# A change to a kernel

A Trainium2 kernel in Tile. Each change is traced through the code before it is run; then its result is given, and at the end why.

## The inputs

The reference program's inputs, by name, type and shape:

~~~text
x: float32 [625, 1024]
src: int32 [20000]
dst: int32 [20000]
edge_type_2: int32 [20000]
L0_gnn_ln_weight: float32 [1024]
L0_gnn_W_rel: float32 [2, 1024, 286]
L0_gnn_W_root: float32 [1024, 286]
L0_gnn_conv_bias: float32 [286]
L0_gnn_wo_weight: float32 [286, 1024]
L0_ffn_rW: float32 [1024, 8]
L0_ffn_rb: float32 [8]
L0_ffn_W1: float32 [8, 1024, 256]
L0_ffn_b1: float32 [8, 256]
L0_ffn_W2: float32 [8, 256, 1024]
L0_ffn_b2: float32 [8, 1024]
L0_ffn_sW1: float32 [2, 1024, 256]
L0_ffn_sb1: float32 [2, 256]
L0_ffn_sW2: float32 [2, 256, 1024]
L0_ffn_sb2: float32 [2, 1024]
~~~

## The kernel

This version passes the check below.

~~~python
from contextlib import ExitStack
import concourse.bass as bass
import concourse.tile as tile
from concourse import mybir
from concourse._compat import with_exitstack
from concourse.masks import make_identity
F32 = mybir.dt.float32
F32R = mybir.dt.float32r
F16 = mybir.dt.float16
I32 = mybir.dt.int32
AF = mybir.ActivationFunctionType
ALU = mybir.AluOpType
AX = mybir.AxisListType
N = 625
NP = 626
D = 1024
E = 20000
R = 2
F = 286
FP = 288
H = 256
NE = 8
NS = 2
TP = 125
NT = N // TP
KD = D // 128
HK = H // 128
LN_EPS = 1e-5
T5_EPS = 1e-6
EP = 125
EC = E // EP
ER = EC // 2
SH = 313
SPLIT = 2048.0
ROUND = 1.5 * 2.0**23
CB = 8
NB = EC // CB
WIN = 63
BASE_STEP = 31
BASE_0 = -14
DVE_BLOCKS = ()
EARLY = 12
KEYS = R * N
DK = R * TP
RANKS = (1, 5, 2, 6, 3, 7, 4, 0)
CAPS = (2, 1, 2, 1, 2, 1, 2, 3)
CT0 = [sum(CAPS[:k]) for k in range(NE + 1)]
T0 = CT0[NE]
LATE = 128 * CT0[NE - 1]
XT = 5
NTILE = T0 + XT
UNITS = []
for _k in range(NE):
    for _a in range(0, CAPS[_k], 2):
        UNITS.append((_k, CT0[_k] + _a, min(2, CAPS[_k] - _a)))
FM = F - 256
ST = 96
def block_base(b):
    return BASE_STEP * b + BASE_0
@with_exitstack
def gnn_ffn_kernel(
    ctx: ExitStack,
    tc: tile.TileContext,
    x: bass.AP,
    src: bass.AP,
    dst: bass.AP,
    edge_type: bass.AP,
    ln_w: bass.AP,
    W_rel: bass.AP,
    W_root: bass.AP,
    conv_bias: bass.AP,
    wo: bass.AP,
    rW: bass.AP,
    rb: bass.AP,
    W1: bass.AP,
    b1: bass.AP,
    W2: bass.AP,
    b2: bass.AP,
    sW1: bass.AP,
    sb1: bass.AP,
    sW2: bass.AP,
    sb2: bass.AP,
    out: bass.AP,
):
    nc = tc.nc
    const = ctx.enter_context(tc.tile_pool(name="const", bufs=1))
    small = ctx.enter_context(tc.tile_pool(name="small", bufs=3))
    mem = ctx.enter_context(tc.tile_pool(name="mem", bufs=1))
    dram = ctx.enter_context(tc.tile_pool(name="dram", bufs=1, space=bass.MemoryType.DRAM))
    psum = ctx.enter_context(tc.tile_pool(name="psum", bufs=1, space=bass.MemoryType.PSUM))
    gnn = ExitStack()
    gmem = gnn.enter_context(tc.tile_pool(name="gmem", bufs=1))
    early = ExitStack()
    emem = early.enter_context(tc.tile_pool(name="emem", bufs=1))
    proj = ExitStack()
    pmem = proj.enter_context(tc.tile_pool(name="pmem", bufs=1, side="right"))
    def ps(tag, name):
        return psum.tile([128, 512], F32, tag=tag, name=name, bufs={"mm": 3, "ct": 3, "cb": 2}[tag])
    def column_pair(name):
        return [mem.tile([128, KD, NP], F32R, tag=f"col{i}", name=f"{name}{i}") for i in range(2)]
    def row_tile(shape, dtype, name):
        return mem.tile(shape, dtype, tag="row", name=name, bufs=5)
    def pair_tile(shape, dtype, name):
        return mem.tile(shape, dtype, tag="pair", name=name, bufs=2)
    def bcast_rows(v, parts):
        return bass.AP(tensor=v.tensor, offset=v.offset, ap=[[0, parts], [1, v.shape[0]]])
    def mm3(o, a, b, start, stop):
        nc.tensor.matmul(o, a[0], b[0], start=start, stop=False)
        nc.tensor.matmul(o, a[0], b[1], start=False, stop=False)
        nc.tensor.matmul(o, a[1], b[0], start=False, stop=stop)
    def low_part(lo, value, hi):
        nc.vector.tensor_tensor(lo, value, hi.bitcast(F32), op=ALU.subtract)
    xh = mem.tile([TP, NT, D], F32, name="xh")
    root = gmem.tile([TP, NT, 256 + ST], F32, name="root")
    lnw = root.rearrange("p t f -> p (t f)")[:, :D]
    wraw = {}
    def load_x(*tiles):
        for t in tiles:
            nc.sync.dma_start(xh[:, t, :], x[t * TP : (t + 1) * TP, :])
    def load_wg(r):
        v = (W_rel[r] if r < R else W_root).rearrange("(q k) f -> q k f", k=KD)
        if r < R:
            w = pair_tile([128, KD, F], F32, f"wgr_{r}")
            wraw[r] = [w[:, : KD // 2], w[:, KD // 2 :]]
        else:
            wraw[r] = [row_tile([128, KD // 2, F], F32, f"wgr_{r}_{i}") for i in range(2)]
        for i in range(2):
            nc.sync.dma_start(wraw[r][i], v[:, i * KD // 2 : (i + 1) * KD // 2])
    load_x(0)
    nc.scalar.dma_start(lnw, bcast_rows(ln_w, TP))
    load_wg(0)
    load_x(1, 2)
    hns = {0: row_tile([TP, KD, 128], F32, "hn_0")}
    ei = row_tile([ER, 3, 2, EP], I32, "ei")
    for i, v in enumerate((dst, edge_type, src)):
        nc.sync.dma_start(ei[:, i], v.rearrange("(h r p) -> r h p", h=2, p=EP))
    load_x(3, 4)
    load_wg(1)
    iota = const.tile([128, SH + 1], F16, name="iota")
    nc.gpsimd.iota(iota, pattern=[[1, SH + 1]], base=0, channel_multiplier=0,
                   allow_small_or_imprecise_dtypes=True)
    ident = const.tile([128, 128], F32, name="ident")
    make_identity(nc, ident)
    steps = const.tile([128, 2, 128], F16, name="steps")
    nc.vector.tensor_sub(steps[:, 1, :127], ident[:, 1:], ident[:, :127])
    nc.vector.tensor_scalar(steps[:, 0, :127], steps[:, 1, :127], 0.5, None, op0=ALU.mult)
    ones16 = const.tile([TP, 128], F16, name="ones16")
    nc.gpsimd.memset(ones16, 1.0)
    blk = const.tile([ER, 2], I32, name="blk")
    nc.gpsimd.iota(blk, pattern=[[ER, 2]], base=0, channel_multiplier=1)
    base2 = const.tile([ER, 2], F32, name="base2")
    nc.vector.tensor_scalar(blk, blk, 3, None, op0=ALU.arith_shift_right)
    nc.vector.tensor_scalar(base2, blk, 2.0 * BASE_STEP, 2.0 * BASE_0 - 0.5, op0=ALU.mult, op1=ALU.add)
    eT = emem.tile([EP, 3, EC], F32, name="eT")
    nkey, srcm, sval = eT[:, 0], eT[:, 1], eT[:, 2]
    def edges():
        ef = row_tile([ER, 3, 2, EP], F32, "ef")
        tmp = emem.tile([ER, 2, EP], F32, name="etmp")
        nc.vector.scalar_tensor_tensor(ef[:, 0], ei[:, 0], 2.0, ei[:, 1], op0=ALU.mult, op1=ALU.add)
        nc.vector.scalar_tensor_tensor(tmp, ei[:, 1], -1.0, ei[:, 1], op0=ALU.add, op1=ALU.mult)
        nc.vector.tensor_scalar(tmp, tmp, 0.0, 8192.0, op0=ALU.not_equal, op1=ALU.mult)
        nc.vector.tensor_add(ef[:, 0], ef[:, 0], tmp)
        for h in range(2):
            nc.vector.tensor_scalar(ef[:, 0, h], ef[:, 0, h], -1.0, base2[:, h : h + 1], op0=ALU.mult, op1=ALU.add)
        nc.vector.tensor_scalar(tmp, ei[:, 2], SH - 0.5, None, op0=ALU.is_gt)
        nc.vector.scalar_tensor_tensor(ef[:, 1], tmp, -float(SH), ei[:, 2], op0=ALU.mult, op1=ALU.add)
        nc.vector.tensor_scalar(ef[:, 2], tmp, SPLIT - 1.0, 1.0, op0=ALU.mult, op1=ALU.add)
        p = ps("mm", "p_edges")
        pv = p[:EP, : 3 * EC].rearrange("p (q h r) -> p q h r", q=3, h=2)
        for q in range(3):
            for h in range(2):
                nc.tensor.transpose(pv[:, q, h, :], ef[:, q, h, :], ident[:ER, :ER])
        nc.vector.tensor_copy(eT, p[:EP, : 3 * EC].rearrange("p (q c) -> p q c", q=3))
    ok = const.tile([TP, 1], F32, name="ok")
    n_far = const.tile([1, 1], I32, name="n_far")
    def outside():
        far = emem.tile([EP, EC + 1], F32, name="far")
        nc.vector.tensor_scalar(far[:, :EC], nkey, float(WIN), None, op0=ALU.add)
        nc.vector.tensor_mul(far[:, :EC], far[:, :EC], far[:, :EC])
        nc.vector.tensor_scalar(far[:, :EC], far[:, :EC], float(WIN) ** 2, None, op0=ALU.is_gt)
        nc.vector.tensor_reduce(far[:, EC:], far[:, :EC], axis=AX.X, op=ALU.add)
        far16 = emem.tile([EP, 1], F16, name="far16")
        nc.vector.tensor_copy(far16, far[:, EC:])
        p = ps("mm", "p_far")
        nc.tensor.matmul(p[:TP, :1], ones16[:, :TP], far16, start=True, stop=True)
        nc.vector.tensor_copy(n_far, p[:1, :1])
        nc.vector.tensor_scalar(ok, p[:TP, :1], 0.5, None, op0=ALU.is_lt)
    cb = emem.tile([TP, F], F32, name="cb")
    nc.scalar.dma_start(cb, bcast_rows(conv_bias, TP))
    rb_t = const.tile([TP, NE], F32, name="rb_t")
    nc.scalar.dma_start(rb_t, bcast_rows(rb, TP))
    rw_t = emem.tile([128, KD, NE], F32, name="rw_t")
    nc.scalar.dma_start(rw_t, rW.rearrange("(q k) e -> q k e", k=KD))
    NB1 = NS + NE
    vec = emem.tile([NB1, H], F32, name="vec")
    nc.scalar.dma_start(vec[:NS], sb1)
    nc.scalar.dma_start(vec[NS:], b1)
    def rsqrt(a, name):
        n = a.shape[-1]
        c = small.tile([TP, 3, 2 * NT], F32, tag="rsq", name=name)
        r, q, o = (c[:, i, :n] for i in range(3))
        nc.scalar.activation(r, a, AF.Ln)
        nc.scalar.activation(r, r, AF.Exp, scale=-0.5)
        nc.vector.tensor_mul(q, r, a)
        nc.vector.tensor_mul(q, q, r)
        nc.vector.tensor_scalar(q, q, -0.5, 1.5, op0=ALU.mult, op1=ALU.add)
        nc.vector.tensor_mul(o, r, q)
        return o
    def stats(row, mv, name):
        st = small.tile([TP, 2, 6], F32, tag="st", name=name + "s")
        for s in range(2):
            nc.vector.bn_stats(st[:, s, :], row[:, s * 512 : (s + 1) * 512])
        nc.vector.bn_aggr(mv, st.rearrange("p a b -> p (a b)"))
    def grouped(row):
        return row.rearrange("p (q k) -> p k q", k=KD)
    mvs = small.tile([TP, NT, 2], F32, name="mvs", bufs=1)
    rows = small.tile([TP, 3, NT], F32, name="rows", bufs=1)
    rstd, one, shift = (rows[:, i] for i in range(3))
    def center(t):
        stats(xh[:, t, :], mvs[:, t], f"ln1_{t}")
        if t not in hns:
            hns[t] = row_tile([TP, KD, 128], F32, f"hn_{t}")
        nc.vector.scalar_tensor_tensor(hns[t], grouped(xh[:, t, :]), mvs[:, t, :1], grouped(lnw),
                                       op0=ALU.subtract, op1=ALU.mult)
    def scales(t0, t1):
        n, name = t1 - t0, f"ln1_{t0}"
        mean, var = mvs[:, t0:t1, 0], mvs[:, t0:t1, 1]
        a = small.tile([TP, 2 * NT], F32, tag="nrm", name=name + "a")
        nc.vector.tensor_scalar(a[:, :n], var, 1.0 + T5_EPS, T5_EPS * LN_EPS, op0=ALU.mult, op1=ALU.add)
        nc.vector.tensor_scalar(a[:, n : 2 * n], var, LN_EPS, None, op0=ALU.add)
        r = rsqrt(a[:, : 2 * n], name + "r")
        nc.vector.tensor_copy(rstd[:, t0:t1], r[:, :n])
        nc.vector.tensor_scalar(one[:, t0:t1], r[:, n : 2 * n], 1.0, None, op0=ALU.add)
        nc.vector.scalar_tensor_tensor(shift[:, t0:t1], mean, -1.0, r[:, n : 2 * n], op0=ALU.mult, op1=ALU.mult)
    def to_columns(t, row, col, tags):
        for g in range(2):
            p = ps(tags[g], f"p_t{g}_{t}")
            pv = p[:, : 4 * TP].rearrange("p (k n) -> p k n", k=4)
            for k in range(4):
                nc.tensor.transpose(pv[:, k, :], row[:, 4 * g + k, :], ident[:TP, :TP])
            o = [c[:, 4 * g : 4 * g + 4, t * TP : (t + 1) * TP] for c in col]
            nc.scalar.copy(o[0], pv)
            low_part(o[1], pv, o[0])
    wg = {}
    def split_wg(r):
        hi = pmem.tile([128, KD, F], F32R, tag=f"wgh{r}", name=f"wgh_{r}")
        lo = pmem.tile([128, KD, F], F32R, tag=f"wgl{r}", name=f"wgl_{r}")
        for i in range(2):
            k = slice(i * KD // 2, (i + 1) * KD // 2)
            nc.scalar.copy(hi[:, k], wraw[r][i])
            low_part(lo[:, k], wraw[r][i], hi[:, k])
        wg[r] = (hi, lo)
    def project(m, r):
        p = ps("mm", f"p_proj_{m}_{r}")
        o = p[:TP, :F]
        rng = slice(m * TP, (m + 1) * TP)
        for k in range(KD):
            mm3(o, [c[:, k, rng] for c in nT], [c[:, k, :] for c in wg[r]], k == 0, k == KD - 1)
        scale = rstd[:, m : m + 1]
        if r < R:
            nc.scalar.activation(P[0][:, m, r, :F], o, AF.Copy, scale=scale)
            nc.vector.scalar_tensor_tensor(P[1][:, m, r, :F], o, scale, P[0][:, m, r, :F].bitcast(F32),
                                           op0=ALU.mult, op1=ALU.subtract)
        else:
            nc.scalar.activation(root[:, m, :F], o, AF.Copy, scale=scale)
            nc.gpsimd.tensor_add(root[:, m, :F], root[:, m, :F], cb)
    U = {}
    def count_block(b):
        p = ps("cb", f"p_cnt_{b}")
        for j in range(CB):
            c = b * CB + j
            oh_k = emem.tile([EP, 128], F16, tag="oh_k", name=f"ohk_{c}", bufs=8)
            if b in DVE_BLOCKS:
                nc.vector.tensor_scalar(oh_k, iota[:EP, :128], nkey[:, c : c + 1], 0.0, op0=ALU.add, op1=ALU.is_gt)
            else:
                nc.scalar.activation(oh_k, iota[:EP, :128], AF.Sign, bias=nkey[:, c : c + 1])
            oh_s = emem.tile([EP, SH + 1], F16, tag="oh_s", name=f"ohs_{c}", bufs=8)
            nc.vector.tensor_scalar(oh_s, iota[:EP, : SH + 1], srcm[:, c : c + 1], sval[:, c : c + 1],
                                    op0=ALU.is_equal, op1=ALU.mult)
            nc.tensor.matmul(p[:, : SH + 1], oh_k, oh_s, start=(j == 0), stop=(j == CB - 1))
        u = emem.tile([128, 2 * SH], F16, tag="U", name=f"U_{b}", bufs=5)
        t = emem.tile([128, SH], F32, tag="Ut", name=f"Ut_{b}", bufs=2)
        nc.scalar.activation(t, p[:, :SH], AF.Copy, scale=1.0 / SPLIT, bias=ROUND)
        nc.scalar.activation(u[:, SH:], t, AF.Copy, bias=-ROUND)
        last = nc.vector.scalar_tensor_tensor(u[:, :SH], u[:, SH:], -SPLIT, p[:, :SH], op0=ALU.mult, op1=ALU.add)
        U[b] = u
        return last.ins
    def block_keys(b):
        lo = R * block_base(b)
        return lo, lo + R * WIN
    CT = {}
    def blocks_of(d):
        return [b for b in range(NB) if block_keys(b)[0] < DK * (d + 1) and block_keys(b)[1] > DK * d]
    def source_major(d):
        pc = [ps("ct", f"p_ct_{d}_{i}") for i in range(3)]
        for n, b in enumerate(blocks_of(d)):
            k0, k1 = block_keys(b)
            a, z = max(k0, DK * d), min(k1, DK * (d + 1))
            for m in range(NT):
                at = 256 * (m % 2) + a - DK * d
                nc.tensor.matmul(pc[m // 2][:TP, at : at + z - a], U[b][:, m * TP : (m + 1) * TP],
                                 steps[:, int(b in DVE_BLOCKS), a - k0 : z - k0], start=(n == 0 and m % 2 == 0),
                                 stop=(b == blocks_of(d)[-1]), skip_group_check=True)
        ct = row_tile([TP, NT, R, TP], F32R, f"ct_{d}")
        for i in range(3):
            w = 2 if i < 2 else 1
            pv = pc[i][:TP].rearrange("p (m c) -> p m c", m=2)[:, :w, :DK].rearrange(
                "p m (n r) -> p m r n", r=R)
            nc.scalar.activation(ct[:, 2 * i : 2 * i + w], pv, AF.Copy, scale=ok)
        CT[d] = ct
    def means(d, r, p):
        o = root[:, d, :F]
        inv = small.tile([TP, 2], F32, tag="inv", name=f"inv_{d}_{r}")
        nc.vector.tensor_scalar(inv[:, 0:1], p[:TP, F : F + 1], 1.0, None, op0=ALU.max)
        nc.vector.reciprocal(inv[:, 1:2], inv[:, 0:1])
        nc.vector.scalar_tensor_tensor(o, p[:TP, :F], inv[:, 1:2], o, op0=ALU.mult, op1=ALU.add)
    def aggregate(d):
        for r in range(R):
            p = ps("mm", f"p_agg_{d}_{r}")
            for m in range(NT):
                for i in range(2):
                    nc.tensor.matmul(p[:TP, :FP], CT[d][:, m, r, :], P[i][:, m, r, :],
                                     start=(m == 0 and i == 0), stop=(m == NT - 1 and i == 1))
            means(d, r, p)
    def stack3(row, at, n, name):
        hi = small.tile([TP, 32], F32R, tag="hi3", name=name)
        v = row[:, at : at + n]
        nc.vector.tensor_copy(hi[:, :n], v)
        low = row[:, at + 64 : at + 64 + n]
        nc.vector.tensor_sub(low, v, hi[:, :n].bitcast(F32))
        nc.vector.tensor_copy(row[:, at : at + 64].rearrange("p (a b) -> p a b", a=2)[:, :, :n],
                              hi[:, :n].bitcast(F32)[:, None, :].to_broadcast([TP, 2, n]))
    def elu(d):
        z = root[:, d, :F]
        e = gmem.tile([TP, F], F32, tag="elu", name=f"elu_{d}", bufs=2)
        nc.vector.tensor_scalar(e, z, 0.0, None, op0=ALU.min)
        nc.scalar.activation(e, e, AF.Exp)
        nc.vector.scalar_tensor_tensor(z, e, -1.0, z, op0=ALU.add, op1=ALU.max)
        stack3(root[:, d, :], 256, FM + 1, f"elhi_{d}")
    def general():
        cols = [mem.tile([128, KD * NP], F32, tag=f"col{i}", name=f"gen{i}") for i in range(2)]
        C32 = [cols[0][:TP, m * KEYS : (m + 1) * KEYS] for m in range(NT - 1)] + [cols[1][:TP, :KEYS]]
        P32 = cols[1][:TP, KEYS : KEYS + NT * R * FP].rearrange("p (m r f) -> p m r f", m=NT, r=R)
        aux = pmem.tile([TP, 2 * EC], F32, tag="wgh0", name="gen_aux")
        srcf, gkey = aux[:, :EC], aux[:, EC:]
        giota = pmem.tile([TP, KEYS], F16, tag="wgh1", name="giota")
        step = 418
        goh = pmem.tile([EP, 2, N + 1 + step], F16, tag="wgh2", name="goh")
        nc.gpsimd.iota(giota, pattern=[[1, KEYS]], base=0, channel_multiplier=0,
                       allow_small_or_imprecise_dtypes=True)
        nc.vector.tensor_scalar(srcf, sval, 1.5, float(SH), op0=ALU.is_gt, op1=ALU.mult)
        nc.vector.tensor_add(srcf, srcf, srcm)
        for b in range(NB):
            cs = slice(b * CB, (b + 1) * CB)
            nc.vector.tensor_scalar(gkey[:, cs], nkey[:, cs], -1.0, float(R * block_base(b)) - 0.5,
                                    op0=ALU.mult, op1=ALU.add)
        nc.vector.tensor_tensor(P32, P[0].bitcast(F32), P[1].bitcast(F32), op=ALU.add)
        for c0 in range(0, KEYS, step):
            cn = min(step, KEYS - c0)
            accs = [ps("ct", f"g_{c0}_{m}") if m < 3 else ps("cb", f"g_{c0}_{m}") for m in range(NT)]
            for c in range(EC):
                oh_s, oh_k = goh[:, c % 2, :N], goh[:, c % 2, N + 1 :]
                nc.vector.tensor_scalar(oh_s, giota[:EP, :N], srcf[:, c : c + 1], None, op0=ALU.is_equal)
                nc.vector.tensor_scalar(oh_k[:, :cn], giota[:EP, c0 : c0 + cn], gkey[:, c : c + 1], None,
                                        op0=ALU.is_equal)
                for m in range(NT):
                    nc.tensor.matmul(accs[m][:TP, :cn], oh_s[:, m * TP : (m + 1) * TP], oh_k[:, :cn],
                                     start=(c == 0), stop=(c == EC - 1))
            for m in range(NT):
                nc.vector.tensor_copy(C32[m][:, c0 : c0 + cn], accs[m][:TP, :cn])
        for d in range(NT):
            for r in range(R):
                p = ps("mm", f"g_agg_{d}_{r}")
                for m in range(NT):
                    lhs = C32[m][:, d * DK : (d + 1) * DK].rearrange("p (n r) -> p r n", r=R)[:, r, :]
                    nc.tensor.matmul(p[:TP, :FP], lhs, P32[:, m, r, :], start=(m == 0), stop=(m == NT - 1))
                means(d, r, p)
    bT = const.tile([128, HK, NB1], F32, name="bT")
    def transpose_b1():
        p = ps("mm", "p_vec")
        for t in range(HK):
            nc.tensor.transpose(p[:, t * NB1 : (t + 1) * NB1], vec[:, t * 128 : (t + 1) * 128],
                                ident[:NB1, :NB1])
        nc.vector.tensor_copy(bT, p[:, : HK * NB1].rearrange("p (t e) -> p t e", t=HK))
    ysc = dram.tile([NTILE * 128, D], F32, name="ysc")
    def fill_further():
        at, end = T0 * 128, NTILE * 128
        while at < end:
            n = min(N, end - at)
            nc.sync.dma_start(ysc[at : at + n, :], x[:n, :])
            at += n
    rws = const.tile([128, KD, 2 * NE], F32R, name="rws")
    def split_router():
        nc.vector.tensor_copy(rws[:, :, :NE], rw_t)
        low_part(rws[:, :, NE:], rw_t, rws[:, :, :NE])
    nc.scalar.preload_act_table_set("natural_log_exp_and_others")
    nT = column_pair("nT")
    def columns_of_norm(t):
        center(t)
        to_columns(t, hns[t], nT, ("mm", "ct"))
    P = {}
    def place_projections():
        for i in range(2):
            P[i] = pair_tile([TP, NT, R, FP], F32R, f"P{i}")
        nc.gpsimd.memset(P[0][:, :, :, F:].bitcast(F32), 0.0)
        nc.gpsimd.memset(P[0][:, :, :, F : F + 1].bitcast(F32), 1.0)
        nc.gpsimd.memset(P[1][:, :, :, F:].bitcast(F32), 0.0)
    ready = [blocks_of(d)[-1] for d in range(NT)]
    columns_of_norm(0)
    split_wg(0)
    columns_of_norm(1)
    scales(0, 2)
    columns_of_norm(2)
    columns_of_norm(3)
    edges()
    columns_of_norm(4)
    load_wg(2)
    split_wg(1)
    place_projections()
    scales(2, NT)
    nc.gpsimd.memset(root[:, :, F:], 0.0)
    nc.vector.tensor_copy(root[:, :, F], shift)
    units = [(m, r) for r in range(R + 1) for m in range(NT)]
    blocks = list(range(NB))
    def next_block():
        b = blocks.pop(0)
        count_block(b)
        if b in ready:
            source_major(ready.index(b))
    for n in range(EARLY):
        if n == 1:
            outside()
            transpose_b1()
            split_router()
        if n == 2:
            split_wg(2)
        for _ in range(max(1, -(-len(units) // (EARLY - n)))):
            if units:
                project(*units.pop(0))
        next_block()
    far_reg = nc.values_load(n_far[:1, :1], min_val=0, max_val=E)
    with tc.If(far_reg > 0):
        general()
    proj.close()
    ws = ctx.enter_context(tc.tile_pool(name="ws", bufs=1, side="right"))
    wsp = [ctx.enter_context(tc.tile_pool(name="wsp0", bufs=1, side="right"))]
    raws, pairs, splits = [], {}, [0]
    def raw_tile(name):
        return ws.tile([128, 2 * D], F32, tag="raw", name=name, bufs=3)
    w1_of = lambda v: v.rearrange("p (k t q) -> p k t q", k=KD, t=HK)
    w2_of = lambda v: v.rearrange("p (t d) -> p t d", t=HK)
    def split(raw, name, shape):
        i = splits[0] % 3
        splits[0] += 1
        v = wsp[min(i, 1)].tile([128, 2, 2 * D], F32R, tag=f"split{i}", name=name)
        for c in (slice(0, D), slice(D, 2 * D)):
            nc.scalar.copy(v[:, 0, c], raw[:, c])
            low_part(v[:, 1, c], raw[:, c], v[:, 0, c])
        return shape(v[:, 0]), shape(v[:, 1])
    wor = raw_tile("wor")
    nc.sync.dma_start(wor.rearrange("p (t m) -> p t m", t=2), wo[:256].rearrange("(t p) m -> p t m", p=128))
    wos = row_tile([ST, D], F32, "wos")
    for g in range(3):
        nc.gpsimd.memset(wos[32 * g : 32 * g + 32], 0.0 if g == 1 else 1.0)
        nc.sync.dma_start(wos[32 * g : 32 * g + FM], wo[256:])
    def load_static(w, name):
        raw = raw_tile(name)
        if "w1" in name:
            nc.sync.dma_start(raw, w.rearrange("(p k) h -> p (k h)", p=128))
        else:
            nc.sync.dma_start(w2_of(raw), w.rearrange("(t p) d -> p t d", p=128))
        raws.append((raw, name))
    load_static(sW1[0], "s1w1")
    wo_hi, wo_lo = split(wor, "wo", w2_of)
    wo_st = gmem.tile([ST, D], F32R, name="wo_st")
    nc.scalar.copy(wo_st, wos)
    low_part(wo_st[32:64], wos[32:64], wo_st[32:64])
    load_static(sW1[1], "s2w1")
    load_static(sW2[0], "s1w2")
    def split_next():
        raw, name = raws.pop(0)
        pairs[name] = split(raw, name, w1_of if "w1" in name else w2_of)
    eTs = {}
    def columns_of_elu(d):
        p = ps("ct", f"p_elT_{d}")
        pv = p[:, : 3 * TP].rearrange("p (k n) -> p k n", k=3)
        for k in range(3):
            n = 128 if k < 2 else ST
            nc.tensor.transpose(pv[:n, k, :], root[:, d, 128 * k : 128 * k + n], ident[:TP, :TP])
        hi = gmem.tile([128, 3, TP], F32R, tag="eTh", name=f"eTh_{d}", bufs=2)
        lo = gmem.tile([128, 2, TP], F32R, tag="eTl", name=f"eTl_{d}", bufs=2)
        nc.scalar.copy(hi[:, :2], pv[:, :2])
        nc.scalar.copy(hi[:ST, 2], pv[:ST, 2])
        low_part(lo, pv[:, :2], hi[:, :2])
        eTs[d] = (hi, lo)
    h2s = {}
    h2d = dram.tile([N, D], F32, name="h2d")
    def output_proj(d):
        hi, lo = eTs[d]
        for s in range(2):
            cols = slice(s * 512, (s + 1) * 512)
            p = ps("mm", f"p_y_{d}_{s}")
            for k in range(2):
                mm3(p[:TP, :], [hi[:, k, :], lo[:, k, :]], [wo_hi[:, k, cols], wo_lo[:, k, cols]], k == 0, False)
            nc.tensor.matmul(p[:TP, :], hi[:ST, 2, :], wo_st[:, cols], start=False, stop=True)
            nc.vector.scalar_tensor_tensor(xh[:, d, cols], xh[:, d, cols], one[:, d : d + 1], p[:TP, :],
                                           op0=ALU.mult, op1=ALU.add)
        mv = small.tile([TP, 2], F32, tag="mv2", name=f"mv2_{d}")
        stats(xh[:, d, :], mv, f"ln2_{d}")
        mean, var = mv[:, :1], mv[:, 1:]
        a = small.tile([TP, 1], F32, tag="va", name=f"va_{d}")
        nc.vector.tensor_scalar(a, var, LN_EPS, None, op0=ALU.add)
        rstd = rsqrt(a, f"ln2_{d}r")
        nb = small.tile([TP, 1], F32, tag="nb2", name=f"nb2_{d}")
        nc.vector.scalar_tensor_tensor(nb, mean, -1.0, rstd, op0=ALU.mult, op1=ALU.mult)
        h2 = row_tile([TP, KD, 128], F32, f"h2_{d}")
        nc.scalar.activation(h2, grouped(xh[:, d, :]), AF.Identity, scale=rstd, bias=nb)
        nc.sync.dma_start(h2d[d * TP : (d + 1) * TP, :], h2.rearrange("p k q -> p (k q)"))
        h2s[d] = h2
    h2T = column_pair("h2T")
    for c in h2T:
        nc.gpsimd.memset(c[:, :, N:].bitcast(F32), 0.0)
    gates = const.tile([TP, NT, NE], F32, name="gates")
    def gate(d0, d1):
        n = (d1 - d0) * TP + (d1 - d0) % 2
        p = ps("ct", f"p_gate_{d0}")
        for k in range(KD):
            for i in range(2):
                nc.tensor.matmul(p[: 2 * NE, :n], rws[:, k, :], h2T[i][:, k, d0 * TP : d0 * TP + n],
                                 start=(k == 0 and i == 0), stop=(k == KD - 1 and i == 1))
        g = gmem.tile([2 * NE, 2 * TP], F32, tag="gT", name=f"gT_{d0}")
        nc.scalar.copy(g[:, :n], p[: 2 * NE, :n])
        p = ps("ct", f"p_gateT_{d0}")
        for d in range(d0, d1):
            o = p[:TP, (d - d0) * 2 * NE : (d - d0 + 1) * 2 * NE]
            nc.tensor.transpose(o, g[:, (d - d0) * TP : (d - d0 + 1) * TP], ident[: 2 * NE, : 2 * NE])
        for d in range(d0, d1):
            o = p[:TP, (d - d0) * 2 * NE : (d - d0 + 1) * 2 * NE]
            nc.vector.tensor_add(gates[:, d], o[:, :NE], rb_t)
            nc.vector.tensor_add(gates[:, d], gates[:, d], o[:, NE:])
            order_gates(d)
        n = d1 - d0
        top = small.tile([TP, 2], F32, tag="top", name=f"top_{d0}")[:, :n]
        nc.vector.tensor_reduce(top, gates[:, d0:d1], axis=AX.X, op=ALU.max)
        nc.vector.tensor_sub(ex[:, d0:d1], gates[:, d0:d1], top[:, :, None].to_broadcast([TP, n, NE]))
        return nc.scalar.activation(ex[:, d0:d1], ex[:, d0:d1], AF.Exp).ins
    lower = const.tile([128, NE, NE], F32, name="lower")
    nc.gpsimd.iota(lower, pattern=[[1, NE], [-1, NE]], base=0, channel_multiplier=0,
                   allow_small_or_imprecise_dtypes=True)
    nc.vector.tensor_scalar(lower, lower, 0.0, None, op0=ALU.is_gt)
    order = const.tile([TP, NT, NE], F32, name="order")
    ex = const.tile([TP, NT, NE], F32, name="ex")
    sel16 = const.tile([TP, NT, NE], F16, name="sel16")
    def order_gates(d):
        full = [TP, NE, NE]
        t = gmem.tile([TP, 2, NE, NE], F32, tag="order", name=f"order_{d}")
        other = gates[:, d, None, :].to_broadcast(full)
        own = gates[:, d, :, None].to_broadcast(full)
        nc.vector.tensor_tensor(t[:, 0], other, own, op=ALU.is_equal)
        nc.vector.tensor_tensor(t[:, 1], other, own, op=ALU.is_gt)
        nc.vector.tensor_mul(t[:, 0], t[:, 0], lower[:TP])
        nc.vector.tensor_add(t[:, 1], t[:, 1], t[:, 0])
        nc.vector.tensor_reduce(order[:, d], t[:, 1], axis=AX.X, op=ALU.add)
        nc.vector.tensor_scalar(sel16[:, d], order[:, d], 1.5, None, op0=ALU.is_lt)
    for s in range(NT + 2):
        if s < NT:
            while len(CT) <= s:
                next_block()
            aggregate(s)
            elu(s)
        if 0 < s <= NT:
            columns_of_elu(s - 1)
            output_proj(s - 1)
        if blocks:
            next_block()
        if not blocks and len(wsp) == 1:
            early.close()
            wsp.append(ctx.enter_context(tc.tile_pool(name="wsp1", bufs=1, side="right")))
        if len(wsp) > 1 and splits[0] < 3:
            split_next()
        if 1 < s:
            to_columns(s - 2, h2s[s - 2], h2T, ("ct", "ct"))
        if s in (3, 5, 6):
            softened = gate(s - 3 if s < 6 else 4, s - 1)
    gnn.close()
    ffn = ctx.enter_context(tc.tile_pool(name="ffn", bufs=1))
    def fi(shape, name):
        return ffn.tile(shape, F32, name=name)
    def counted(name, pattern, mult=0, base=0, parts=128):
        t = ffn.tile([parts] + [n for _, n in pattern], F32, name=name)
        nc.gpsimd.iota(t, pattern=pattern, base=base, channel_multiplier=mult,
                       allow_small_or_imprecise_dtypes=True)
        return t
    FULL = [128, NE, NE]
    erow = counted("erow", [[1, NE]])
    pcol = counted("pcol", [[128, HK]], mult=1)
    tok = counted("tok", [[TP, NT]], mult=1, base=1)
    tri = ffn.tile([TP, TP], F16, name="tri")
    tri32 = ffn.tile([TP, TP], F32, tag="hf", name="tri32", bufs=2)
    nc.gpsimd.iota(tri32, pattern=[[1, TP]], base=0, channel_multiplier=-1, allow_small_or_imprecise_dtypes=True)
    nc.vector.tensor_scalar(tri, tri32, 0.0, None, op0=ALU.is_gt)
    table = fi([128, 3, NE], "table")
    capc = fi([128, NE], "capc")
    rrow = fi([128, NE], "rrow")
    for k in range(NE):
        nc.gpsimd.memset(rrow[:, k : k + 1], float(RANKS[k]))
        nc.gpsimd.memset(table[:, 0, k : k + 1], 128.0 * CAPS[k])
        nc.gpsimd.memset(table[:, 1, k : k + 1], 128.0 * CT0[k])
        nc.gpsimd.memset(capc[:, k : k + 1], (63.5 - 128.0 * CAPS[k]) / 128.0)
    slots = fi([TP, 2, NT], "slots")
    w2c = fi([TP, 2, NT], "w2c")
    sidx = ffn.tile([TP, 4, NT], I32, name="sidx")
    wch = fi([TP, 4, NT], "wch")
    tidx = ffn.tile([128, NTILE], I32, name="tidx")
    widx = ffn.tile([128, 1 + HK, NE], I32, name="widx")
    xwidx = ffn.tile([128, 1 + HK, XT], I32, name="xwidx")
    n_x = ffn.tile([128, 1], I32, name="n_x")
    bk = fi([128, NE, HK], "bk")
    bx = fi([128, XT, HK], "bx")
    wst = {}
    def rows_of(idx, expert):
        nc.vector.tensor_scalar(idx[:, 0], expert, 128.0, pcol[:, :1], op0=ALU.mult, op1=ALU.add)
        for t in range(HK):
            nc.vector.tensor_scalar(idx[:, 1 + t], expert, float(H), pcol[:, t : t + 1], op0=ALU.mult, op1=ALU.add)
    def route():
        V = nc.vector
        t_a = ffn.tile([128, 1024], F32, tag="y", name="t_a", bufs=2)
        t_c = ffn.tile([128, 512], F32, tag="hT", name="t_c", bufs=2)
        def part(t, at, shape):
            n = 1
            for m in shape[1:]:
                n *= m
            v = t[: shape[0], at : at + n]
            names = "abcd"[: len(shape) - 1]
            return v.rearrange(f"p ({' '.join(names)}) -> p {' '.join(names)}",
                               **{c: m for c, m in zip(names, shape[1:])})
        wide = [TP, NT, NE]
        p = ps("cb", "p_pos")
        pn = p[:, NT * NE : (NT + 1) * NE]
        for d in range(NT):
            o = p[:TP, d * NE : (d + 1) * NE]
            for j in range(d):
                nc.tensor.matmul(o, ones16[:, :TP], sel16[:, j], start=(j == 0), stop=False, skip_group_check=True)
            nc.tensor.matmul(o, tri, sel16[:, d], start=(d == 0), stop=True, skip_group_check=True)
        for d in range(NT):
            nc.tensor.matmul(pn, ones16, sel16[:, d], start=(d == 0), stop=(d == NT - 1), skip_group_check=True)
        n8 = fi([128, 2, NE], "n8")
        V.tensor_copy(n8[:, 0], pn)
        V.tensor_copy(n8[:, 1], erow)
        size = fi([128, NE], "size")
        V.scalar_tensor_tensor(size, n8[:, 0], -float(NE), erow, op0=ALU.mult, op1=ALU.add)
        t64 = part(t_a, 960, FULL)
        V.tensor_tensor(t64, size[:, None, :].to_broadcast(FULL), size[:, :, None].to_broadcast(FULL), op=ALU.is_lt)
        rank8 = fi([128, NE], "rank8")
        V.tensor_reduce(rank8, t64, axis=AX.X, op=ALU.add)
        onto = fi(FULL, "onto")
        V.tensor_tensor(onto, rank8[:, :, None].to_broadcast(FULL), rrow[:, None, :].to_broadcast(FULL),
                        op=ALU.is_equal)
        ranked = onto.rearrange("p e k -> p k e")
        t128 = part(t_a, 640, [128, 2, NE, NE])
        nk = fi([128, 2, NE], "nk")
        for i in range(2):
            V.tensor_mul(t128[:, i], ranked, n8[:, i, None, :].to_broadcast(FULL))
        V.tensor_reduce(nk, t128, axis=AX.X, op=ALU.add)
        rows_of(widx, nk[:, 1])
        xt = fi([128, NE], "xt")
        V.scalar_tensor_tensor(xt, nk[:, 0], 1.0 / 128.0, capc, op0=ALU.mult, op1=ALU.add)
        V.tensor_scalar(xt, xt, ROUND, -ROUND, op0=ALU.add, op1=ALU.add)
        V.tensor_scalar(xt, xt, 0.0, None, op0=ALU.max)
        V.tensor_mul(t64, lower, xt[:, None, :].to_broadcast(FULL))
        xb = fi([128, NE], "xb")
        V.tensor_reduce(xb, t64, axis=AX.X, op=ALU.add)
        V.scalar_tensor_tensor(table[:, 2], xb, 128.0, table[:, 0], op0=ALU.mult, op1=ALU.subtract)
        V.tensor_sub(table[:, 2], table[:, 2], table[:, 1])
        V.tensor_scalar(table[:, 2], table[:, 2], 128.0 * T0, None, op0=ALU.add)
        t192 = part(t_a, 768, [128, 3, NE, NE])
        for i in range(3):
            V.tensor_mul(t192[:, i], onto, table[:, i, None, :].to_broadcast(FULL))
        tab = fi([128, 3, NE], "tab")
        V.tensor_reduce(tab, t192, axis=AX.X, op=ALU.add)
        slot = fi(wide, "slot")
        ext = fi(wide, "ext")
        pos = p[:TP, : NT * NE].rearrange("p (d e) -> p d e", d=NT)
        V.tensor_tensor(ext, pos, tab[:TP, 0, None, :].to_broadcast(wide), op=ALU.is_ge)
        V.tensor_mul(ext, ext, tab[:TP, 2, None, :].to_broadcast(wide))
        V.tensor_tensor(slot, pos, tab[:TP, 1, None, :].to_broadcast(wide), op=ALU.add)
        V.tensor_add(slot, slot, ext)
        pick = fi([TP, 2, NT, NE], "pick")
        tsl = fi([TP, 2, NT, NE], "tsl")
        for c in range(2):
            V.tensor_scalar(pick[:, c], order, float(c), None, op0=ALU.is_equal)
            V.tensor_mul(tsl[:, c], pick[:, c], slot)
        sl = fi([TP, 2, NT], "sl")
        V.tensor_reduce(sl, tsl, axis=AX.X, op=ALU.add)
        V.tensor_copy(slots, sl)
        sq = fi([TP, 2, NT], "sq")
        V.tensor_scalar(sq, sl, 1.0 / 128.0, -63.5 / 128.0, op0=ALU.mult, op1=ALU.add)
        V.tensor_scalar(sq, sq, ROUND, -ROUND, op0=ALU.add, op1=ALU.add)
        V.scalar_tensor_tensor(sl, sq, -128.0, sl, op0=ALU.mult, op1=ALU.add)
        at = ffn.tile([TP, 2, NT, 128], F16, tag="hT", name="at", bufs=2)
        tile_of = part(t_c, 128, [TP, 2, NT, NTILE])
        tile16 = ffn.tile([TP, 2, NT, NTILE], F16, name="tile16")
        for c in range(2):
            s1, s2 = [TP, NT, 128], [TP, NT, NTILE]
            V.tensor_tensor(at[:, c], iota[:TP, None, :128].to_broadcast(s1), sl[:, c, :, None].to_broadcast(s1),
                            op=ALU.is_equal)
            V.tensor_tensor(tile_of[:, c], iota[:TP, None, :NTILE].to_broadcast(s2),
                            sq[:, c, :, None].to_broadcast(s2), op=ALU.is_equal)
            V.tensor_mul(tile16[:, c], tile_of[:, c], tok[:TP, :, None].to_broadcast(s2))
        pt = ps("cb", "p_tidx")
        for c in range(2):
            for d in range(NT):
                nc.tensor.matmul(pt[:, :NTILE], at[:, c, d], tile16[:, c, d], start=(c == 0 and d == 0),
                                 stop=(c == 1 and d == NT - 1))
        V.tensor_scalar(tidx, pt[:, :NTILE], -1.0, 0.0, op0=ALU.add, op1=ALU.max)
        V.tensor_mul(ex, ex, sel16)
        tot = fi([TP, 2, NT], "tot")
        V.tensor_reduce(tot[:, 0], ex, axis=AX.X, op=ALU.add)
        V.reciprocal(tot[:, 1], tot[:, 0])
        w = row_tile([TP, NT, ST], F32, "w")
        nc.gpsimd.memset(w, 0.0)
        V.memset(w[:, :, :NS], 1.0)
        V.tensor_mul(ex, ex, tot[:, 1, :, None].to_broadcast(wide))
        V.tensor_scalar(w[:, :, NS : NS + NE], ex, float(NS), None, op0=ALU.mult)
        for c in range(2):
            V.tensor_mul(tsl[:, c], pick[:, c], ex)
        V.tensor_reduce(w2c, tsl, axis=AX.X, op=ALU.add)
        for d in range(NT):
            stack3(w[:, d, :], 0, NS + NE, f"whi_{d}")
        wst[0] = w
        bcast = [128, NE, HK, NE]
        tb = part(t_c, 0, bcast)
        for t in range(HK):
            V.tensor_mul(tb[:, :, t], ranked, bT[:, t, None, NS:].to_broadcast(FULL))
        V.tensor_reduce(bk, tb, axis=AX.X, op=ALU.add)
        xi = fi([128, NE], "xi")
        V.tensor_add(xi, xb, xt)
        V.tensor_copy(n_x, xi[:, NE - 1 :])
        xs = [128, XT, NE]
        t1, t2 = fi(xs, "xt1"), fi(xs, "xt2")
        tiles = erow[:, :XT, None].to_broadcast(xs)
        V.tensor_tensor(t1, xb[:, None, :].to_broadcast(xs), tiles, op=ALU.is_le)
        V.tensor_tensor(t2, xi[:, None, :].to_broadcast(xs), tiles, op=ALU.is_gt)
        V.tensor_mul(t1, t1, t2)
        V.tensor_mul(t2, t1, nk[:, 1, None, :].to_broadcast(xs))
        xe = fi([128, XT], "xe")
        V.tensor_reduce(xe, t2, axis=AX.X, op=ALU.add)
        rows_of(xwidx, xe)
        for t in range(HK):
            V.tensor_mul(t2, t1, bk[:, None, :, t].to_broadcast(xs))
            V.tensor_reduce(bx[:, :, t], t2, axis=AX.X, op=ALU.add)
    def order_picks():
        V = nc.vector
        v = fi([TP, 6, NT], "picks")
        low, high, first, other, t1, t2 = (v[:, i] for i in range(6))
        V.tensor_tensor(low, slots[:, 0], slots[:, 1], op=ALU.min)
        V.tensor_tensor(high, slots[:, 0], slots[:, 1], op=ALU.max)
        V.tensor_tensor(first, slots[:, 0], slots[:, 1], op=ALU.is_lt)
        V.tensor_scalar(other, first, -1.0, 1.0, op0=ALU.mult, op1=ALU.add)
        for i, s, end in ((0, low, LATE), (1, high, T0 * 128)):
            V.tensor_mul(t1, first, w2c[:, i])
            V.tensor_mul(t2, other, w2c[:, 1 - i])
            V.tensor_add(t1, t1, t2)
            V.scalar_tensor_tensor(wch[:, 2 + i], s, float(end) - 0.5, t1, op0=ALU.is_gt, op1=ALU.mult)
            V.tensor_sub(wch[:, i], t1, wch[:, 2 + i])
            V.tensor_scalar(sidx[:, i], s, float(end - 1), None, op0=ALU.min)
            V.tensor_copy(sidx[:, 2 + i], s)
    def output_biases():
        v = pair_tile([ST, D + NP], F32R, "bias")
        b2x, wT = v[:, :D], v[:, D : D + N]
        nc.scalar.copy(b2x, b2r)
        low_part(b2x[32:64], b2r[32:64], b2x[32:64])
        for a, b in ((0, 3), (3, NT)):
            p = ps("mm", f"p_wT_{a}")
            for d in range(a, b):
                nc.tensor.transpose(p[:ST, (d - a) * TP : (d - a + 1) * TP], wst[0][:, d, :], ident[:TP, :TP])
            nc.vector.tensor_copy(wT[:, a * TP : b * TP], p[:ST, : (b - a) * TP])
        return b2x, wT
    W1v = W1.rearrange("e (p k) h -> (e p) (k h)", p=128)
    W2v = W2.rearrange("e h d -> (e h) d")
    def gather(o, table, idx):
        nc.gpsimd.indirect_dma_start(out=o, out_offset=None, in_=table,
                                     in_offset=bass.IndirectOffsetOnAxis(ap=idx, axis=0))
    def gather_w1(raw, idx, k):
        gather(raw, W1v, idx[:, 0, k : k + 1])
    def gather_w2(raw, idx, k):
        for t in range(HK):
            gather(raw[:, t * D : (t + 1) * D], W2v, idx[:, 1 + t, k : k + 1])
    def load_ranked(k, j):
        name = f"w{j + 1}_{k}"
        raw = raw_tile(name)
        (gather_w2 if j else gather_w1)(raw, widx, k)
        raws.append((raw, name))
    CUTS = ((0, 314), (314, NP))
    def hidden_tile(name):
        return ffn.tile([128, 314], F32, tag="hf", name=name, bufs=2)
    def shared_in(i, cut):
        w1 = pairs[f"s{i + 1}w1"]
        a, z = CUTS[cut]
        for t in range(HK):
            p = ps("mm", f"p_h_{i}_{t}_{a}")
            for k in range(KD):
                mm3(p[:, : z - a], [c[:, k, t, :] for c in w1], [c[:, k, a:z] for c in h2T], k == 0, k == KD - 1)
            hf = hidden_tile(f"hs_{i}_{t}_{a}")
            with tc.issue_after(softened):
                nc.scalar.activation(hf[:, : z - a], p[:, : z - a], AF.Gelu, bias=bT[:, t, i : i + 1])
            nc.vector.tensor_copy(shs[i][:, 0, t, a:z], hf[:, : z - a])
            low_part(shs[i][:, 1, t, a:z], hf[:, : z - a], shs[i][:, 0, t, a:z])
    xgs, xgTs, hTs = {}, {}, {}
    def fetch(u):
        _, t0, n = UNITS[u]
        xgs[u] = []
        for i in range(n):
            xg = row_tile([128, D], F32, f"xg_{u}_{i}")
            gather(xg, h2d, tidx[:, t0 + i : t0 + i + 1])
            xgs[u].append(xg)
    def turn(u, tiles):
        c = mem.tile([128, 2 * KD * 256], F32R, tag=f"col{turns[0] % 2}", name=f"xgT_{u}")
        turns[0] += 1
        if len(tiles) > 1:
            xgT = c.rearrange("p (j k n) -> p j k n", j=2, k=KD)
        else:
            xgT = c[:, : 2 * KD * 128].rearrange("p (k j n) -> p j k n", j=2, k=KD)
        for i, xg in enumerate(tiles):
            for g in range(2):
                p = ps("cb", f"p_xg_{u}_{i}_{g}")
                pv = p.rearrange("p (k n) -> p k n", k=4)
                for k in range(4):
                    nc.tensor.transpose(pv[:, k, :], xg[:, (4 * g + k) * 128 : (4 * g + k + 1) * 128], ident)
                o = [xgT[:, j, 4 * g : 4 * g + 4, i * 128 : (i + 1) * 128] for j in range(2)]
                nc.scalar.copy(o[0], pv)
                low_part(o[1], pv, o[0])
        return xgT
    turns = [0]
    def hidden(u, w1, xgT, n, bias):
        hT = ffn.tile([128, 2, HK, 256], F32R, tag="hT", name=f"hT_{u}", bufs=2)
        for t in range(HK):
            p = ps("mm", f"p_h_{u}_{t}")
            hf = hidden_tile(f"hf_{u}_{t}")[:, :n]
            if n > 128:
                for k in range(KD):
                    mm3(p[:, :n], [c[:, k, t, :] for c in w1], [xgT[:, j, k, :] for j in range(2)],
                        k == 0, k == KD - 1)
                pre = p[:, :n]
            else:
                for k in range(KD):
                    for i in range(2):
                        nc.tensor.matmul(p[:, : 2 * n], w1[i][:, k, t, :], xgT[:, :, k, :],
                                         start=(k == 0 and i == 0), stop=(k == KD - 1 and i == 1))
                nc.scalar.copy(hf, p[:, n : 2 * n])
                nc.vector.tensor_add(hf, hf, p[:, :n])
                pre = hf
            nc.scalar.activation(hf, pre, AF.Gelu, bias=bias[:, t : t + 1])
            nc.vector.tensor_copy(hT[:, 0, t, :n], hf)
            low_part(hT[:, 1, t, :n], hf, hT[:, 0, t, :n])
        return hT
    def results(u, w2, hT, t0, n):
        for i in range(n):
            y = ffn.tile([128, D], F32, tag="y", name=f"y_{u}_{i}", bufs=2)
            rng = slice(i * 128, (i + 1) * 128)
            for s in range(2):
                cols = slice(s * 512, (s + 1) * 512)
                p = ps("ct", f"p_o_{u}_{i}_{s}")
                for k in range(HK):
                    mm3(p, [hT[:, j, k, rng] for j in range(2)], [c[:, k, cols] for c in w2], k == 0, k == HK - 1)
                nc.scalar.copy(y[:, cols], p)
            at = (t0 + i) * 128
            nc.sync.dma_start(ysc[at : at + 128, :], y)
    def first_layer(u):
        k, _, n = UNITS[u]
        hTs[u] = hidden(u, pairs[f"w1_{k}"], xgTs.pop(u), n * 128, bk[:, k])
    def second_layer(u):
        k, t0, n = UNITS[u]
        results(u, pairs[f"w2_{k}"], hTs.pop(u), t0, n)
    stream = [(0, 0), (1, 0), (0, 1)]
    for k in range(NE - 1):
        stream += [(k + 2, 0), (k + 1, 1)]
    def load_next():
        if stream:
            k, j = stream.pop(0)
            if k < NE:
                load_ranked(k, j)
            else:
                load_static(sW2[1], "s2w2")
    def shared_out(d, i, bias):
        rng = slice(d * TP, (d + 1) * TP)
        w2 = pairs[f"s{i + 1}w2"]
        for s in range(2):
            cols = slice(s * 512, (s + 1) * 512)
            p = ps("ct" if (2 * d + s) % 2 else "mm", f"p_s_{i}_{d}_{s}")
            for k in range(HK):
                mm3(p[:TP, :], [shs[i][:, j, k, rng] for j in range(2)], [c[:, k, cols] for c in w2],
                    k == 0, k == HK - 1 and not bias)
            if bias:
                nc.tensor.matmul(p[:TP, :], bias[1][:, rng], bias[0][:, cols], start=False, stop=True)
            nc.vector.scalar_tensor_tensor(xh[:, d, cols], p[:TP, :], 1.0 / NS, xh[:, d, cols],
                                           op0=ALU.mult, op1=ALU.add)
    split_next()
    route()
    b2r = row_tile([ST, D], F32, "b2r")
    nc.gpsimd.memset(b2r, 0.0)
    for g in range(3):
        nc.scalar.dma_start(b2r[32 * g : 32 * g + NS], sb2)
        nc.scalar.dma_start(b2r[32 * g + NS : 32 * g + NS + NE], b2)
    for _ in range(3):
        load_next()
    fetch(0)
    fetch(1)
    shs = [pair_tile([128, 2, HK, NP], F32R, f"hT_{i}") for i in range(NS)]
    shared_in(0, 0)
    shared_in(1, 0)
    shared_in(0, 1)
    split_next()
    load_next()
    shared_in(1, 1)
    split_next()
    load_next()
    xgTs[0] = turn(0, xgs.pop(0))
    for d in range(NT):
        shared_out(d, 0, None)
    split_next()
    order_picks()
    bias = output_biases()
    ygs = {}
    def collect(d, c):
        yg = row_tile([TP, D], F32, f"yg_{d}_{c}")
        gather(yg, ysc[: (LATE, T0 * 128, NTILE * 128, NTILE * 128)[c]], sidx[:, c, d : d + 1])
        ygs[d, c] = yg
    def combine(d, c):
        nc.vector.scalar_tensor_tensor(xh[:, d, :], ygs.pop((d, c)), wch[:, c, d : d + 1], xh[:, d, :],
                                       op0=ALU.mult, op1=ALU.add)
    def store(d):
        nc.sync.dma_start(out[d * TP : (d + 1) * TP, :], xh[:, d, :])
    last_of = {k: max(u for u in range(len(UNITS)) if UNITS[u][0] == k) for k in range(NE)}
    NU = len(UNITS)
    for u in range(NU + 1):
        if u < NU:
            first_layer(u)
        if u + 1 < NU:
            xgTs[u + 1] = turn(u + 1, xgs.pop(u + 1))
        if u < NU and u == last_of[UNITS[u][0]] and UNITS[u][0] + 1 < NE:
            split_next()
            load_next()
        if u + 2 < NU:
            fetch(u + 2)
        if u:
            second_layer(u - 1)
            if u - 1 == last_of[UNITS[u - 1][0]] and UNITS[u - 1][0] + 1 < NE:
                split_next()
                load_next()
        if u == NU - 1:
            for d in range(NT):
                collect(d, 0)
            for d in range(NT):
                combine(d, 0)
    for d in range(NT):
        shared_out(d, 1, bias)
    for d in range(NT):
        collect(d, 1)
    for d in range(NT):
        combine(d, 1)
        store(d)
    x_reg = nc.values_load(n_x[:1, :1], min_val=0, max_val=XT)
    def further(i):
        raw = raw_tile(f"xw1_{i}")
        gather_w1(raw, xwidx, i)
        xg = row_tile([128, D], F32, f"xxg_{i}")
        gather(xg, h2d, tidx[:, T0 + i : T0 + i + 1])
        w1 = split(raw, f"xw1_{i}", w1_of)
        hT = hidden(f"x{i}", w1, turn(f"x{i}", [xg]), 128, bx[:, i])
        raw = raw_tile(f"xw2_{i}")
        gather_w2(raw, xwidx, i)
        results(f"x{i}", split(raw, f"xw2_{i}", w2_of), hT, T0 + i, 1)
        if i + 1 < XT:
            with tc.If(x_reg > i + 1):
                further(i + 1)
    with tc.If(x_reg > 0):
        fill_further()
        further(0)
        for d in range(NT):
            for c in range(2, 4):
                collect(d, c)
                combine(d, c)
            store(d)
_INS = [
    "x", "src", "dst", "edge_type_2", "L0_gnn_ln_weight", "L0_gnn_W_rel", "L0_gnn_W_root",
    "L0_gnn_conv_bias", "L0_gnn_wo_weight", "L0_ffn_rW", "L0_ffn_rb", "L0_ffn_W1", "L0_ffn_b1",
    "L0_ffn_W2", "L0_ffn_b2", "L0_ffn_sW1", "L0_ffn_sb1", "L0_ffn_sW2", "L0_ffn_sb2",
]
_OUTS = [((N, D), "float32")]
def kernel(**inputs):
    import numpy as _np
    import concourse.bacc as _bacc
    import concourse.tile as _tile
    from concourse import mybir as _mybir
    from concourse.bass_utils import run_bass_kernel_spmd as _run
    nc = _bacc.Bacc("TRN2", target_bir_lowering=False, num_devices=1)
    arrays, args = {}, []
    for name in _INS:
        a = _np.ascontiguousarray(inputs[name])
        arrays[f"in_{name}_dram"] = a
        args.append(nc.dram_tensor(f"in_{name}_dram", a.shape, _mybir.dt.from_np(a.dtype), kind="ExternalInput").ap())
    for i, (shape, dtype) in enumerate(_OUTS):
        dt = _mybir.dt.from_np(_np.dtype(dtype))
        args.append(nc.dram_tensor(f"out_{i}_dram", shape, dt, kind="ExternalOutput").ap())
    with _tile.TileContext(nc) as tc:
        gnn_ffn_kernel(tc, *args)
    r = _run(nc, [arrays], core_ids=[0])
    return r.results[0]["out_0_dram"]
~~~

## The check

Each version is built for the chip and then run in the instruction-level simulator with its race detector on. The run must end, and the outputs must be finite and agree with the reference within bounds. A version can fail by a data race, a semaphore race, a deadlock, NaN or inf, wrong values, a read of memory that it has not written, or a refusal by the build. The simulator fills memory that was never written with NaN and refuses most reads of bytes that still belong to an earlier tile. Tile gives a tile its slot at its first write; tiles of one tag take their slots in the order in which the code first writes them, while other ready work may be reordered; a deadlock over slots is found when the kernel is built.

## Change 1, to the kernel above

~~~diff
--- before.py
+++ after.py
@@ -130,7 +130,7 @@
     nc.scalar.dma_start(lnw, bcast_rows(ln_w, TP))
     load_wg(0)
     load_x(1, 2)
-    hns = {0: row_tile([TP, KD, 128], F32, "hn_0")}
+    hns = {t: row_tile([TP, KD, 128], F32, f"hn_{t}") for t in range(3)}
     ei = row_tile([ER, 3, 2, EP], I32, "ei")
     for i, v in enumerate((dst, edge_type, src)):
         nc.sync.dma_start(ei[:, i], v.rearrange("(h r p) -> r h p", h=2, p=EP))
@@ -220,8 +220,8 @@
         stats(xh[:, t, :], mvs[:, t], f"ln1_{t}")
         if t not in hns:
             hns[t] = row_tile([TP, KD, 128], F32, f"hn_{t}")
-        nc.vector.scalar_tensor_tensor(hns[t], grouped(xh[:, t, :]), mvs[:, t, :1], grouped(lnw),
-                                       op0=ALU.subtract, op1=ALU.mult)
+        return nc.vector.scalar_tensor_tensor(hns[t], grouped(xh[:, t, :]), mvs[:, t, :1], grouped(lnw),
+                                              op0=ALU.subtract, op1=ALU.mult).ins
     def scales(t0, t1):
         n, name = t1 - t0, f"ln1_{t0}"
         mean, var = mvs[:, t0:t1, 0], mvs[:, t0:t1, 1]
@@ -396,8 +396,9 @@
     nc.scalar.preload_act_table_set("natural_log_exp_and_others")
     nT = column_pair("nT")
     def columns_of_norm(t):
-        center(t)
+        centered = center(t)
         to_columns(t, hns[t], nT, ("mm", "ct"))
+        return centered
     P = {}
     def place_projections():
         for i in range(2):
@@ -406,21 +407,30 @@
         nc.gpsimd.memset(P[0][:, :, :, F : F + 1].bitcast(F32), 1.0)
         nc.gpsimd.memset(P[1][:, :, :, F:].bitcast(F32), 0.0)
     ready = [blocks_of(d)[-1] for d in range(NT)]
-    columns_of_norm(0)
-    split_wg(0)
+    units = [(m, r) for r in range(R + 1) for m in range(NT)]
+    def next_projections(n):
+        for _ in range(n):
+            if units:
+                project(*units.pop(0))
+    with tc.issue_after(columns_of_norm(0)):
+        split_wg(0)
     columns_of_norm(1)
     scales(0, 2)
+    place_projections()
+    next_projections(1)
     columns_of_norm(2)
+    next_projections(1)
     columns_of_norm(3)
+    scales(2, 4)
+    next_projections(1)
+    columns_of_norm(4)
+    scales(4, NT)
+    next_projections(1)
     edges()
-    columns_of_norm(4)
     load_wg(2)
     split_wg(1)
-    place_projections()
-    scales(2, NT)
     nc.gpsimd.memset(root[:, :, F:], 0.0)
     nc.vector.tensor_copy(root[:, :, F], shift)
-    units = [(m, r) for r in range(R + 1) for m in range(NT)]
     blocks = list(range(NB))
     def next_block():
         b = blocks.pop(0)
@@ -434,9 +444,7 @@
             split_router()
         if n == 2:
             split_wg(2)
-        for _ in range(max(1, -(-len(units) // (EARLY - n)))):
-            if units:
-                project(*units.pop(0))
+        next_projections(-(-len(units) // (EARLY - n)))
         next_block()
     far_reg = nc.values_load(n_far[:1, :1], min_val=0, max_val=E)
     with tc.If(far_reg > 0):
~~~

### Trace

1. The diff, hunk by hunk.
- Hunk 1: `hns` calls `row_tile` for `hn_0`, `hn_1`, `hn_2` (tag "row", bufs=5, pool `mem`).
- Hunks 2 and 3: `center` and `columns_of_norm` return the instruction that writes `hns[t]`.
- Hunk 4: `split_wg(0)` goes under `tc.issue_after`. `place_projections()` (tag "pair", bufs=2: `P0`, `P1`) moves ahead of `split_wg(1)`. Four `project(m, 0)` calls move in among the norm steps (PSUM tag "mm"). `scales(2, NT)` becomes `scales(2, 4)` and `scales(4, NT)`. `edges()` moves after `columns_of_norm(4)`.
- Hunk 5: the EARLY loop calls `next_projections`, without the `max(1, ...)`.

2. Tag "row". A slot is taken at the first write, so the earlier `tile()` calls take nothing. First writes in code order: `ei` (DMA), `hn_0` to `hn_4`, `ef`, `wgr_2_0`, `wgr_2_1`. Does moving `edges()` jam the five slots? `ei` stays live until `edges()`. `ei` and `hn_0` to `hn_3` fill five slots. `hn_4` needs one more. `hn_0` is read only by the transposes of `to_columns(0, ...)`, which need nothing later, so its slot comes free. `ef` and the two `wgr_2` tiles follow as `hn_1`, `hn_2`, `hn_3` are released. Four slots rotate beside `ei`, and this tag does not block itself.

3. Tag "pair", the tiles. `pair_tile` is `mem.tile(shape, dtype, tag="pair", name=name, bufs=2)`. In `load_wg(r)` with `r < R`: `w = pair_tile([128, KD, F], F32, f"wgr_{r}")`. The unchanged prologue calls `load_wg(0)` and then `load_wg(1)`, both before any norm work. The order of first writes is therefore:
- `wgr_0`, written by `nc.sync.dma_start(wraw[0][i], ...)`: first slot.
- `wgr_1`, written by the DMAs of `load_wg(1)`: second slot.
- `P0`, first written by `nc.gpsimd.memset(P[0][:, :, :, F:]...)`: needs a released slot.
- `P1`, first written by `nc.gpsimd.memset(P[1][:, :, :, F:]...)`: needs a released slot.

4. Tag "pair", the releases. `wgr_0` is released after `split_wg(0)`, whose `nc.scalar.copy` and `low_part` are its readers. `P0` takes that slot and holds it until the last `aggregate`. `P1` can then only take the slot of `wgr_1`. That slot is released after the readers in `split_wg(1)`: `nc.scalar.copy(hi[:, k], wraw[1][i])` on ScalarE and `low_part(lo[:, k], wraw[1][i], hi[:, k])` on VectorE. In the passing order `split_wg(1)` stood directly before `place_projections()`. In the new order `split_wg(1)` is written after four projections, each of which writes `P[1][:, m, r, :F]` on VectorE.

5. Does the inverted code order make a cycle? Code order alone does not, since other ready work may be reordered ahead of the blocked write to `P1`. The question is whether `split_wg(1)` depends on anything behind `P1`.
- It reads `wraw[1]`, loaded by DMAs that stand before any norm work in the code and take the free second slot.
- It writes `hi` and `lo` with tags `wgh1` and `wgl1` in `pmem`, bufs=1. These are the first tiles of their tags; `giota` with tag "wgh1" is written later, in `general()`.
- It stands outside the `with tc.issue_after(...)` block, so no added edge holds it.
- It uses no PSUM tile and no "row" tile.

So `split_wg(1)` becomes ready once its two DMAs land, whatever the projections do. It releases `wgr_1`, the memset writes `P1`, and the projections drain. The inversion delays `P1` but the lines show no cycle through it.

6. What is held while `P1` is blocked? "mm" has three banks, first written in this order: `p_t0_0`, `p_t0_1`, `p_proj_0_0`, `p_t0_2`, `p_proj_1_0`, `p_t0_3`, `p_proj_2_0`, `p_t0_4`, `p_proj_3_0`, `p_edges`. The VectorE `scalar_tensor_tensor` into `P[1]` is the last reader of each `p_proj` tile. In the worst case `p_proj_0_0`, `p_proj_1_0` and `p_proj_2_0` hold all three banks, and `p_t0_4`, `edges()` and what follows stall. `load_wg(2)` is first written after `ef` and stalls too. None of these feeds `split_wg(1)`, as step 5 lists its operands. The stall ends when `wgr_1` is released.

7. Operands of the moved projections. `project(m, 0)` reads `nT[:, k, m*125:(m+1)*125]`, `wg[0]` and `rstd[:, m]`.
- `units` starts (0,0), (1,0), (2,0), (3,0), (4,0), (0,1).
- (0,0): `nT` columns 0 to 124 from `columns_of_norm(0)`, `rstd[:, 0]` from `scales(0, 2)`, `wg[0]` from `split_wg(0)`, `P` filled by `place_projections()` one line earlier.
- (1,0): columns 125 to 249 from `columns_of_norm(1)`, `rstd[:, 1]` from `scales(0, 2)`.
- (2,0): after `scales(2, 4)`, which reads `mvs[:, 2:4]`, written by `center(2)` and `center(3)`.
- (3,0): after `scales(4, NT)`; `rstd[:, 3]` came from `scales(2, 4)`.

Every byte read has a writer earlier in the code.

8. The split `scales`. With n = 2 and n = 1, `a[:, : 2 * n]` is 4 and 2 columns of a 10-column tile, and `rsqrt` slices its tile to the same width. The three calls cover columns 0 to 1, 2 to 3 and 4 of `rstd`, `one` and `shift`. `nc.vector.tensor_copy(root[:, :, F], shift)` follows all three. Tags "nrm" and "rsq" have three slots for the three calls.

9. `root` and `lnw`. `lnw` is the first 1024 flat columns of `root`, read by each `center(t)`. The early projections have r = 0 and write only `P`. `nc.gpsimd.memset(root[:, :, F:], 0.0)` and the r = 2 projections come after `center(4)` in the code, so the tracked write-after-read on `root` points the right way.

10. The EARLY loop. Eleven units remain: (4,0), five with r = 1, five with r = 2. At n = 0 the count is ceil(11/12) = 1 and (4,0) runs. At n = 1 ceil(10/11) = 1 gives (0,1), with `wg[1]` set before the loop. At n = 6 ceil(5/6) = 1 gives (0,2), after `split_wg(2)` at n = 2. At n = 10 ceil(1/2) = 1 gives (4,2). At n = 11 the count is 0. All 15 units are emitted before `general()` and `proj.close()`. `outside()` at n = 1 and `count_block` read `eT`, written by `edges()` ahead of the loop.

11. `issue_after`. `columns_of_norm(0)` is evaluated first and returns the VectorE centering instruction. The edge runs from the VectorE `low_part` instructions of `split_wg(0)` to it. The centering reads `xh`, `mvs` and `lnw` only, never `wg[0]`, so the edge closes no loop. No new operand or engine appears, and no pool gains a tag or a larger tile.

12. Weighing. No unwritten read, race or wrong index was found. The one real hazard is the "pair" inversion: `P1` needs the slot that `split_wg(1)` frees, and that call now stands later in the code. If the blocked writes to `P1` were fixed in the VectorE queue ahead of the `low_part` of `split_wg(1)`, the build would report a deadlock. The stated rule lets ready work move ahead, and the lines `hi = pmem.tile(..., tag=f"wgh{r}")` and `lo = pmem.tile(..., tag=f"wgl{r}")` with the early `load_wg(1)` leave `split_wg(1)` free to run. The riskiest new access is the write `P[1][:, 0, 0, :F]` in `project(0, 0)`, closed by those lines. The forecast is a pass, with a deadlock over slots at build as the next most likely outcome.

Verdict before the run: it passes the check (chance of passing: 66 in 100).

### Result

The version passed the check.

## Why change 1 passed

A near version read memory that it had not written, or went out of bounds:

~~~text
RuntimeError: Attempt to read data for sbuf tensor rows_129 (id: 28) accessed memory that's uninitialized
~~~

From that version to this one:

~~~diff
--- before.py
+++ after.py
@@ -422,7 +422,9 @@
     next_projections(1)
     columns_of_norm(3)
+    scales(2, 4)
     next_projections(1)
     columns_of_norm(4)
-    scales(2, NT)
+    scales(4, NT)
+    next_projections(1)
     edges()
     load_wg(2)
~~~

The weakest point is `scale = rstd[:, m : m + 1]` in the projections now interleaved with the norm steps. `units` pops (0,0), (1,0), (2,0), (3,0) in code order, and `rstd` is a view of the tile named "rows", written only by `scales`. The rule comes from the code and the check: a column of `rows` needs a writer earlier in the code than its first reader.

In the near version the third `next_projections(1)`, after `columns_of_norm(3)`, emitted `project(2, 0)`. Only `scales(0, 2)` had been written by then, covering columns 0 and 1; `scales(2, NT)` stood after `columns_of_norm(4)`. The message names `rows_129` but no instruction; the only read of that tile that stands ahead of its writer is `rstd[:, 2:3]` in that projection. The line `scales(2, 4)`, placed before that call, writes columns 2 and 3 and closes it; `scales(4, NT)` covers column 4 before (4,0) in the EARLY loop. In the original kernel every `project` followed both `scales` calls.

The second hazard is present in this version: `P1` needs the "pair" slot of `wgr_1`, freed by the later-written `split_wg(1)`. That call depends on nothing behind `P1`, and the build found no deadlock. Chip behaviour: not run.

The trace in hindsight. Steps 7 and 8 decided it: step 7 matched (2,0) to `scales(2, 4)`, the line the near version lacked. Step 12 named the `P[1]` write as riskiest instead of the `rstd` read, so it ranked the demonstrated fault lower. Step 8 is true of the three `scales` calls but incomplete where it says "Tags "nrm" and "rsq" have three slots for the three calls"; "rsq" is also used by `rsqrt` in each `output_proj`, so it takes 3 + 5 = 8 tiles on 3 slots, harmlessly. Step 6 is false where it says that `load_wg(2)` "stalls too": in its worst case `hn_1` to `hn_3` are already released, and the writes of `ef` need no "mm" bank, so of `edges()` only the transposes into `p_edges` and what reads them wait. Steps 5 and 6 rested on the stated reordering rule, not a guess; the pass settles that the "pair" inversion builds without deadlock.

To carry over. When consumers are moved up between the steps that produce per-tile statistics, list the indices each moved call reads and find, for each, the writing call that stands earlier in the code; a batched writer such as `scales(2, NT)` may have to be split to precede them.
